# A change to a kernel

A Trainium2 kernel in Tile. Each change is traced through the code before it is run; then its result is given, and at the end why.

## The inputs

From the reference program:

~~~python
kernel_name = 'mk_conv_attn_hybrid_d2_conv_nchw256_8f0463'
~~~

The reference program's inputs, by name, type and shape:

~~~text
x: float32 [8, 256, 32, 32]
L0_conv_q_w: float32 [256, 256]
L0_conv_kv_w: float32 [512, 256]
L0_conv_proj_w: float32 [256, 256]
L0_conv_proj_b: float32 [256]
L0_conv_norm_w: float32 [256]
L0_conv_norm_b: float32 [256]
L0_conv_global_tokens: float32 [256]
L0_conv_ln1_w: float32 [1]
L0_conv_ln1_b: float32 [1]
L0_conv_gqk_w: float32 [512, 256]
L0_conv_gqk_b: float32 [512]
L0_conv_dconv_w: float32 [4, 256, 1, 3, 3]
L0_conv_dconv_b: float32 [4, 256]
L1_attn_Wq: float32 [256, 256]
L1_attn_bq: float32 [256]
L1_attn_Wk: float32 [256, 256]
L1_attn_bk: float32 [256]
L1_attn_Wv: float32 [256, 256]
L1_attn_bv: float32 [256]
L1_ffn_Wr: float32 [256, 8]
L1_ffn_br: float32 [8]
L1_ffn_W1: float32 [8, 256, 256]
L1_ffn_b1: float32 [8, 256]
L1_ffn_g1: float32 [8, 256]
L1_ffn_be1: float32 [8, 256]
L1_ffn_m1: float32 [8, 256]
L1_ffn_v1: float32 [8, 256]
L1_ffn_W2: float32 [8, 256, 256]
L1_ffn_b2: float32 [8, 256]
L1_ffn_g2: float32 [8, 256]
L1_ffn_be2: float32 [8, 256]
L1_ffn_m2: float32 [8, 256]
L1_ffn_v2: float32 [8, 256]
L1_ffn_Wo: float32 [8, 256, 256]
L1_ffn_bo: float32 [8, 256]
~~~

## The kernel

This version passes the check below. Parts that the changes do not touch are left out, as marked.

~~~python
from contextlib import ExitStack
from functools import partial
import concourse.bass as bass
import concourse.tile as tile
from concourse import mybir
from concourse._compat import with_exitstack
F32 = mybir.dt.float32
I32 = mybir.dt.int32
AF = mybir.ActivationFunctionType
ALU = mybir.AluOpType
AX = mybir.AxisListType
PSUM = bass.MemoryType.PSUM
DRAM = bass.MemoryType.DRAM
P = 128
C = 256
HW = 1024
# ... lines 17 to 20 left out
NK = 1426
# ... lines 22 to 42 left out
KEY_SLICES = [(0, 512), (512, 512), (1024, 402)]
# ... lines 44 to 46 left out
class Kit:
# ... lines 48 to 50 left out
    def tile(self, pool, shape, tag, bufs=None, slot=None):
        self.n += 1
        if slot is not None:
# ... lines 54 to 59 left out
    def layernorm(self, src, dst, n, eps, work, psum, affine=None):
        nc = self.nc
        for s0 in range(0, n, 512):
            w = min(512, n - s0)
            a, d = src[:, :, s0 : s0 + w], dst[:, :, s0 : s0 + w]
            mean = self.tile(psum, [P, 512], "sm")
# ... lines 66 to 75 left out
            var = self.tile(psum, [P, 512], "sm")
# ... lines 77 to 100 left out
            rb = self.tile(psum, [P, 512], "sm")
            nc.tensor.matmul(
                rb[:, : full * P], lhsT=self.ones, rhs=diag[:, :full, :].rearrange("p t q -> p (t q)"), start=True, stop=True
            )
            if full < len(tiles):
                nc.tensor.matmul(
                    rb[:, full * P : w], lhsT=self.ones[:tw, :], rhs=diag[:tw, full, :tw], start=True, stop=True
                )
            nc.vector.tensor_tensor(d, d, rb[:, None, :w].to_broadcast([P, 2, w]), ALU.mult)
            if affine is not None:
# ... lines 111 to 115 left out
def advance(gen, steps):
    for _ in range(steps):
        if next(gen, gen) is gen:
            return
def chain(*gens):
    for g in gens:
        yield from g
def layer0_general(tc, kit, nb, x, t1, consts, consts8, vecs, q_t, kv_t, proj_t, gqk_t):
    nc = tc.nc
    T = kit.tile
    with ExitStack() as ctx:
        wp = ctx.enter_context(tc.tile_pool(name="w0", bufs=1))
        work = ctx.enter_context(tc.tile_pool(name="work0", bufs=1))
# ... lines 129 to 138 left out
        con = T(wp, [P, K_END], "con")
        nc.scalar.dma_start(con, consts)
        kit.inv = T(wp, [P, P], "inv")
# ... lines 142 to 152 left out
        ident, grp, head = kit.ident, con[:, K_GRP : K_GRP + P], con[:, K_HEAD : K_HEAD + P]
# ... lines 154 to 163 left out
        nc.vector.tensor_tensor(
            glo,
            con[:, K_SEL : K_SEL + 16].rearrange("p (c h) -> p c h", c=2),
# ... lines 167 to 176 left out
        def project_and_convolve(b, m, acc):
            xp, c = xps[b], m % 2
            p = T(work, [P, NK], "p")
            for s0, w in KEY_SLICES:
                ps = T(psum, [P, 512], "sm")
                for k in range(2):
                    nc.tensor.matmul(
                        ps[:, :w],
                        lhsT=kvw[:, k, m * P : (m + 1) * P],
                        rhs=xp[:, k, s0 : s0 + w],
# ... lines 187 to 189 left out
                nc.scalar.copy(p[:, s0 : s0 + w], ps[:, :w])
# ... lines 191 to 217 left out
        def prepare_keys(b):
# ... lines 219 to 242 left out
            xp = xps[b] = T(work, [P, 2, NK], "xp", bufs=2)
            for k in range(2):
                nc.vector.tensor_scalar(
                    xp[:, k, 0:HW], xt[:, k, :], mu[:, k : k + 1], gr[:, k : k + 1], ALU.subtract, ALU.mult
                )
            yield
            img = xp[:, :, 0:HW].rearrange("p k (h w) -> p k h w", h=32)
            def level(s):
                n = SIDES[s]
                return xp[:, :, OFFS[s] : OFFS[s] + n * n].rearrange("p k (h w) -> p k h w", h=n)
# ... lines 253 to 255 left out
            flat = xp[:, :, OFFS[1] : OFFS[2]]
# ... lines 257 to 266 left out
            flat = xp[:, :, OFFS[2] : OFFS[3]]
            nc.gpsimd.tensor_tensor(
                flat, flat, con[:, None, K_S11 : K_S11 + 121].to_broadcast([P, 2, 121]), ALU.mult
# ... lines 270 to 280 left out
            flat = xp[:, :, OFFS[3] : NK]
            nc.vector.tensor_tensor(flat, flat, con[:, None, K_S5 : K_S5 + 25].to_broadcast([P, 2, 25]), ALU.mult)
            yield
            acc = ks[b] = T(work, [P, 2, NK], "acc", bufs=3)
            for m in range(2):
                yield from project_and_convolve(b, m, acc)
            yield from kit.layernorm(acc, acc, NK, 1e-5, work, psum, (vec[:, V_NW:], vec[:, V_NB:]))
        def prepare_values(b):
            acc = vs[b] = T(work, [P, 2, NK], "acc", bufs=3)
            for m in range(2):
                yield from project_and_convolve(b, 2 + m, acc)
            yield from kit.layernorm(acc, acc, NK, 1e-5, work, psum, (vec[:, V_NW:], vec[:, V_NB:]))
# ... lines 293 to 310 left out
        def global_token(b):
            keys = ks[b]
            pg = T(work, [HEADS, NK], "p")
            for s0, w in KEY_SLICES:
                ps = T(psum, [P, 512], "sm")
                for c in range(2):
                    nc.tensor.matmul(
                        ps[:HEADS, :w], lhsT=glo[:, c, :], rhs=keys[:, c, s0 : s0 + w], start=c == 0, stop=c == 1
                    )
                nc.vector.tensor_copy(pg[:, s0 : s0 + w], ps[:HEADS, :w])
# ... lines 321 to 353 left out
            for c in range(2):
                nc.tensor.matmul(
                    ps[:, c : c + 1], lhsT=own[:, c * P : (c + 1) * P], rhs=kit.ones[:HEADS, 0:1], start=True, stop=True
# ... lines 357 to 385 left out
            nc.vector.tensor_tensor(
                wk,
                con[:, None, K_I32 : K_I32 + DH].to_broadcast([P, 2, DH]),
# ... lines 389 to 484 left out
        def attend(n, background, steps):
# ... lines 486 to 488 left out
            for half in range(2):
# ... lines 490 to 501 left out
                for kc, (k0, w) in enumerate(KEY_CHUNKS):
# ... lines 503 to 510 left out
                    if late is not None:
# ... lines 512 to 572 left out
        for n in range(4 * nb):
# ... lines 574 to 582 left out
            if done is not None:
# ... lines 584 to 591 left out
                advance(background, 10**6)
        finish(*done)
class Flow:
    class Engine:
        def __init__(self, flow, name, eng):
            self.flow, self.name, self.eng = flow, name, eng
        def __getattr__(self, op):
            fn = getattr(self.eng, op)
            def call(*args, **kwargs):
                ins = fn(*args, **kwargs)
                self.flow.note(self.name, op, ins, args, kwargs)
                return ins
            if op != "matmul":
                return call
            def product(out, lhsT, rhs, **kwargs):
                if not self.flow.narrow(lhsT, rhs):
                    return call(out, lhsT=lhsT, rhs=rhs, **kwargs)
                for j in range(0, P, DH):
                    call(out[j : j + DH], lhsT=lhsT[:, j : j + DH], rhs=rhs, **kwargs)
            return product
    def __init__(self, tc, kit):
        nc = tc.nc
        self.tc, self.kit = tc, kit
        self.now = dict.fromkeys(("PE", "DVE", "ACT", "POOL", "SP"), 0.0)
        self.last = {}
        self.ready, self.read, self.writer, self.reader, self.slots, self.open = {}, {}, {}, {}, {}, set()
        self.pe = self.Engine(self, "PE", nc.tensor)
        self.ve = self.Engine(self, "DVE", nc.vector)
        self.act = self.Engine(self, "ACT", nc.scalar)
        self.pool = self.Engine(self, "POOL", nc.gpsimd)
        self.sp = self.Engine(self, "SP", nc.sync)
        self.threads = []
        self.held = set()
        self.cut = {}
        self.also = {}
        self.tiled = None
        self.columns = False
        self.left, self.served = [0.0, 0.0], 0.0
        self.credit, self.port = [0.0, 0.0], 0.0
    def tile(self, pool, shape, tag, bufs=1):
        slots = self.slots.setdefault(tag, [None] * bufs)
        own = tag in OWN
        i = min((i for i in range(bufs) if slots[i] not in self.held), key=lambda i: self.end(slots[i]))
        t = self.kit.tile(pool, shape, tag, bufs=bufs, slot=i if own else None)
        if own:
            self.held.add(t.name)
        self.ready[t.name] = self.end(slots[i])
        slots[i] = t.name
        if tag in BUFS:
            self.open.add(t.name)
        return t
    def drop(self, *tiles):
        self.held.difference_update(map(self.key, tiles))
    def vacant(self, tag):
        return any(name not in self.held for name in self.slots.get(tag, [None]))
    def end(self, name):
        if name in self.open:
            return NEVER
        return max(self.ready.get(name, 0.0), self.read.get(name, 0.0))
    def free(self, tag):
        return min(map(self.end, self.slots.get(tag, [None]) + self.slots.get(self.also.get(tag), [])))
    def cost(self, engine, op, out, ins):
# ... lines 654 to 662 left out
        if engine == "PE":
# ... lines 664 to 666 left out
            return c / {None: 1, "rows": 4, "columns": 4, "both": 4 if out.name[:2] == "pv" else 16}[self.tiling(ins)]
# ... lines 668 to 681 left out
    def narrow(self, lhsT, rhs):
        return self.columns and self.tiled is not None and tuple(lhsT.shape) == (P, P) and rhs.free_size() >= P
    @staticmethod
    def tiling(ins):
        rows, columns = ins[0].shape[0], ins[0].shape[-1]
        if rows == columns == DH:
            return "both"
        return "columns" if columns <= DH and rows > 8 else "rows" if rows == DH else None
    def note(self, engine, op, ins, args, kwargs):
        aps = [a for a in (*args, *kwargs.values()) if hasattr(a, "tensor") or hasattr(a, "space")]
        out = kwargs.get("out", args[0] if args else aps[0])
        srcs = [a for a in aps if a is not out]
        prev = self.last.get(engine)
        if prev is not None:
# ... lines 696 to 702 left out
        start = self.now[engine]
        names = [n for a in srcs for n in self.keys(a)]
        outs = self.keys(out)
        for n in (*names, *outs):
            if self.writer.get(n) != engine:
                start = max(start, self.ready.get(n, 0.0))
        for o in outs:
            if self.reader.get(o, engine) != engine:
                start = max(start, self.read.get(o, 0.0))
        cost = self.cost(engine, op, out, srcs)
        if engine == "PE":
            tiling = None if op == "transpose" else self.tiling(srcs)
            if tiling != self.tiled:
                cost += {None: 0.2, "rows": 0.2, "columns": 0.13, "both": 0.2}[tiling]
                self.tiled = tiling
        wide = [a for a in srcs if a.space != PSUM and a.free_size() > 4]
# ... lines 719 to 721 left out
        self.now[engine] = end = start + cost
        lag = 0.15
        if "dma" in op:
            both = out.space == DRAM and srcs[0].space == DRAM
            size = 4e-3 * out.shape[0] * out.free_size() if out.space != DRAM else 4e-3 * srcs[0].shape[0] * srcs[0].free_size()
            lag = self.transfer(engine, end, size * (0.0036 if engine == "POOL" else 0.0054 if both else 0.003))
        for n in {*outs, self.key(out)}:
            self.ready[n] = max(self.ready.get(n, 0.0), end + lag)
            self.writer[n] = "DMA" if "dma" in op else engine
        self.open.difference_update(names)
        for n in {*names, *map(self.key, srcs)}:
            self.read[n] = max(self.read.get(n, 0.0), end + lag)
            self.reader[n] = engine
    def transfer(self, queue, at, work):
        span = max(0.0, at - self.served)
        self.served = max(self.served, at)
        mine, other = queue == "POOL", queue != "POOL"
        left = self.left
        both = 2 * min(left)
        done = min(span, both) / 2
        for i in range(2):
            left[i] = max(0.0, left[i] - done - max(0.0, span - both))
        left[mine] += work
        return 2.2 + left[mine] + min(left[mine], left[other]) + self.served - at
    @staticmethod
    def key(a):
        return a.tensor.name if hasattr(a, "tensor") else a.name
    def split(self, tile, *columns):
        name = self.key(tile)
        self.cut[name] = (0, *columns, 1 << 30)
        for i in range(len(columns) + 1):
            self.ready[f"{name}/{i}"] = self.ready[name]
    def keys(self, a):
        name = self.key(a)
        cut = self.cut.get(name)
        if cut is None:
            return [name]
        return [f"{name}/{i}" for i in range(len(cut) - 1) if cut[i] < a.offset + a.free_size() and a.offset < cut[i + 1]]
    def spawn(self, gen, rank):
        thread = [gen, next(gen, None), rank]
        if thread[1] is not None:
            at = next((i for i, t in enumerate(self.threads) if t[2] > rank), len(self.threads))
            self.threads.insert(at, thread)
        return thread
    def runnable(self, need, rank=0):
        engine, tiles, tag = need
        if engine is None:
            return tiles()
        at = max([self.ready.get(n, 0.0) for t in tiles for n in self.keys(t)], default=0.0)
        pe = self.now["PE"]
        if engine == "PE":
            until = max(pe, self.free("sc") - 0.5)
            slot = self.free(tag) if tag is not None else 0.0
            return (
                not self.closed
                and (self.credit[rank >= FILLER] > 0 or pe < until - 0.5)
                and at + MARGIN <= until
                and slot <= until
            )
        now = self.now[engine]
        return now <= pe + AHEAD[engine] if at <= now + 0.3 else at <= pe + NEAR[engine]
    def resume(self, thread):
        pe = self.now["PE"]
        thread[1] = next(thread[0], None)
        if thread[1] is None:
            self.threads = [t for t in self.threads if t is not thread]
        self.credit[thread[2] >= FILLER] -= self.now["PE"] - pe
    def step(self, pace=None):
        self.closed = pace is None
        if pace is not None:
            for i in range(2):
                self.credit[i] = min(self.credit[i] + pace[i], CAP[i] * pace[i])
        while True:
            thread = next((t for t in self.threads if self.runnable(t[1], t[2])), None)
            if thread is None:
                return
            self.resume(thread)
    def finish(self, done):
        while not done():
            self.credit, self.closed = [1.0, 1.0], False
            thread = next((t for t in self.threads if t[1][0] is None and self.runnable(t[1])), None)
            self.resume(thread or min((t for t in self.threads if self.possible(t[1])), key=self.start))
    def start(self, thread):
        engine, tiles, tag = thread[1]
        at = max([self.ready.get(n, 0.0) for t in tiles for n in self.keys(t)], default=0.0)
        slot = self.free(tag) if tag is not None else 0.0
        return max(at, slot, self.now[engine]) + 0.3 * thread[2]
    def possible(self, need):
        return need[0] is not None and (need[2] is None or self.free(need[2]) < NEVER)
def attention(tc, kit, f, outer, ended, nb, consts, x, t1, t2, hn, bounds, vecs, q_t, kv_t, proj_t, gqk_t, wqk, wqkv, vecs1, w1_d, w1c, gate_d, wrc, vecs2, bnvec, w2_d, h2d, between, pre, held):
    nc = tc.nc
    with ExitStack() as ctx:
        l1, shared = outer
        wp = ctx.enter_context(tc.tile_pool(name="w0", bufs=1))
        work = ctx.enter_context(tc.tile_pool(name="work0", bufs=1))
        psum = ctx.enter_context(tc.tile_pool(name="psum0", bufs=1, space=PSUM))
        def T(pool, shape, tag, bufs=1):
            return f.tile(pool, shape, tag, bufs=bufs)
        def small():
            if f.also and f.free("sx") < min(map(f.end, f.slots.get("sm", [None]))):
# ... lines 822 to 825 left out
        def load_x(b):
            xi = T(between, [P, 2, HW], "xi")
            for k in range(2):
                f.sp.dma_start(xi[:, k, :], x[b, k * P : (k + 1) * P, :])
            return xi
# ... lines 831 to 846 left out
        con = kit.con
        ident, grp = kit.ident, con[:, K_GRP : K_GRP + P]
# ... lines 849 to 873 left out
        def mix():
# ... lines 875 to 879 left out
            ps = small()
# ... lines 881 to 901 left out
            ps = small()
# ... lines 903 to 931 left out
            ps = small()
# ... lines 933 to 938 left out
            ps = small()
# ... lines 940 to 950 left out
            ps = small()
# ... lines 952 to 970 left out
        todo, done, read, freed, key_parts, normalised = [], [], [2], [0], [0], [0]
        def pe(*tiles, tag=None):
            return "PE", tiles, tag
        def ve(*tiles):
            return "DVE", tiles, None
        def act(*tiles, tag=None):
            return "ACT", tiles, tag
        def pool(*tiles):
            return "POOL", tiles, None
        def sp(*tiles):
            return "SP", tiles, None
        def until(cond):
            return None, cond, None
        def source(xp, s0, w):
            xi, xl = xp
            return xi[:, :, s0 : s0 + w] if s0 < HW else xl[:, :, s0 - OFFS[2] : s0 - OFFS[2] + w]
        def halve(p, small_p, c, acc):
            yield pool(p[:, :HW])
            pm = p[:, :HW].rearrange("p (h w) -> p h w", h=32)
            t2 = T(work, [P, 32, 16], "pool")
            f.pool.tensor_tensor(t2, pm[:, :, 0::2], pm[:, :, 1::2], ALU.add)
            yield pool(t2)
            l2 = small_p.rearrange("p (h w) -> p h w", h=16)
            f.pool.tensor_tensor(l2, t2[:, 0::2, :], t2[:, 1::2, :], ALU.add)
            yield act(small_p)
            f.act.activation(
                acc[:, HW : OFFS[2]],
                small_p,
                AF.Identity,
                bias=db(c, 1),
                scale=mid[:, c * 4 + 1 : c * 4 + 2],
            )
            halved.append(acc)
        def maps(xp):
            for m in (2, 3, 0, 1):
                c = m % 2
                yield until(
                    lambda: min(read[0], len(halved)) >= len(todo) - 1 and len(todo) < (3 + 2 * max(freed[0], 2) if freed[0] else 5)
# ... lines 1009 to 1011 left out
                for s0, w in MAP_SLICES:
                    if s0 >= HW:
                        yield until(lambda: len(done) >= len(todo) - 1)
                        f.spawn(halve(p, p[:, HW : OFFS[2]], c, acc), 1)
                    src = source(xp, s0, w)
                    yield pe(src, tag="sm")
                    ps = small()
# ... lines 1019 to 1026 left out
                    f.act.activation(p[:, s0 : s0 + w], ps[:, :w], AF.Copy)
                    for s, n in enumerate(SIDES):
                        a, z = max(OFFS[s], s0), min(OFFS[s] + n * n, s0 + w)
                        if a < z:
                            f.act.activation(
                                acc[:, a:z],
                                ps[:, a - s0 : z - s0],
# ... lines 1034 to 1037 left out
                todo.append((c, p, acc))
# ... lines 1039 to 1041 left out
        pmaps = [T(pool_, [P, NK], f"map{i}") for i, pool_ in enumerate((between, work))]
        for t in pmaps:
            f.split(t, 512, HW)
        first, large, whole, pooled, asked, halved = {}, [], [], [], [], []
# ... lines 1046 to 1052 left out
                for i, tap in enumerate((0, 1, 2, 3, 5, 6, 7, 8)):
                    yield act(vec)
                    f.act.activation(rest[:, 8 * c + i, :], ident, AF.Copy, scale=dw(c, 0, tap))
        def first_maps(xp):
            for m in range(4):
                if m < 2:
                    p = T(work, [P, 4, 512], "pt", bufs=6).rearrange("p j q -> p (j q)")
                    acc = T(l1, [P, NK], "v") if m else T(work, [P, NK], "kn", bufs=3)
                else:
                    p = pmaps[m - 2]
                    acc = T(work, [P, NK], "acc", bufs=3)
                for t in (p, acc):
                    if t is not p or m < 2:
                        f.split(t, 512, HW)
                first[m] = p, acc
            for m, s0 in [(m, s0) for g in (0, 2) for s0 in (0, 512) for m in (g, g + 1)] + [(m, HW) for m in range(4)]:
                if s0 == HW:
                    yield until(lambda: pooled)
                    s0 = OFFS[2]
                w = min(512, NK - s0)
                c = m % 2
                p, acc = first[m]
                src = source(xp, s0, w)
                yield pe(src, tag="sm")
                ps = small()
                for k in range(2):
                    f.pe.matmul(
                        ps[:, :w],
                        lhsT=kvw[:, k, m * P : (m + 1) * P],
                        rhs=src[:, k, :],
                        start=k == 0,
                        stop=k == 1,
                    )
                small_levels = s0 > HW and m < 2
                f.act.activation(
                    ptail[:, m, s0 - HW : s0 - HW + w] if small_levels else p[:, s0 : s0 + w], ps[:, :w], AF.Copy
                )
                for s, n in enumerate(SIDES):
                    a, z = max(OFFS[s], s0), min(OFFS[s] + n * n, s0 + w)
                    if a < z and (m >= 2 or s):
                        f.act.activation(
                            acc[:, a:z],
                            ps[:, a - s0 : z - s0],
                            AF.Identity,
                            bias=db(c, s),
                            scale=mid[:, c * 4 + s : c * 4 + s + 1],
                        )
                if s0 == 512:
                    f.spawn(halve(p, ptail[:, m, :256] if m < 2 else p[:, HW : OFFS[2]], c, acc), 0)
                if (m, s0) == (3, 512):
                    large.append("maps")
                    f.spawn(first_keys(0), 1)
                    f.spawn(first_keys(1), 5)
            whole.append("maps")
        def first_keys(half):
            n = SIDES[0]
            middle, rest = first["diag"]
            for m in range(2):
                p, acc = first[m]
                pin = p[:, : n * n].rearrange("p (h w) -> p h w", h=n)
                yield pe(p[:, : n * n], middle, rest, tag="sm")
                ps = small()
                pout = ps.rearrange("p (h w) -> p h w", w=n)
                for i, tap in enumerate((4, 0, 1, 2, 3, 5, 6, 7, 8)):
                    dy, dx, y0, y1, x0, x1 = windows(tap, n)
                    y0, y1 = max(y0, 16 * half), min(y1, 16 * half + 16)
                    f.pe.matmul(
# ... lines 1120 to 1126 left out
                if ("keys", 1 - half) in large:
                    f.drop(p)
            large.append(("keys", half))
        def taps(c, s, p, acc, base=0):
            n, o = SIDES[s], OFFS[s]
            pin = p[:, o - base : o - base + n * n].rearrange("p (h w) -> p h w", h=n)
            pout = acc[:, o : o + n * n].rearrange("p (h w) -> p h w", h=n)
            for tap in range(9):
                if tap == 4:
                    continue
                dy, dx, y0, y1, x0, x1 = windows(tap, n)
                o_ap = pout[:, y0:y1, x0:x1]
                yield ve(pin[:, y0 + dy : y1 + dy, x0 + dx : x1 + dx], o_ap)
                f.ve.scalar_tensor_tensor(
                    o_ap, pin[:, y0 + dy : y1 + dy, x0 + dx : x1 + dx], dw(c, s, tap), o_ap, ALU.mult, ALU.add
                )
        def first_taps():
            for m in (2, 3):
                yield until(lambda: "maps" in large)
                yield from taps(m - 2, 0, *first[m])
                large.append(("values", m))
                read[0] += 1
            yield until(lambda: whole)
            for m in (0, 1, 2, 3):
                p, acc = first[m]
                for s in range(1, 4):
                    if s == 1:
                        yield until(lambda: acc in halved)
                    yield from taps(m % 2, s, *((ptail[:, m, :], acc, HW) if m < 2 else (p, acc)))
                whole.append(m)
            done.extend(first[m][1] for m in (2, 3, 0, 1))
        def convolve():
            for m in range(4, 4 * nb):
                yield until(lambda: len(todo) > m)
                c, p, acc = todo[m]
                for s in range(4):
                    if s == 1:
                        yield until(lambda: acc in halved)
                    yield from taps(c, s, p, acc)
                    read[0] += s == 0
                done.append(acc)
        def statistics(st, n, eps, mean=None):
            var = T(l1, [P, n], f"var{n}")
            dev = T(l1, [P, n], f"dev{n}")
            if mean is not None:
# ... lines 1172 to 1179 left out
        def by_tokens(accs, dst, k0):
# ... lines 1181 to 1183 left out
            for i in range(0, 4, 2):
                span = slice(chunks[i][0], sum(chunks[i + 1]))
                yield pe(*(acc[:, span] for acc in accs), tag="sm")
                ps = small()
# ... lines 1188 to 1204 left out
            shift = T(work, [P, 4], "tshift", bufs=3)
            f.ve.scalar_tensor_tensor(shift, mean, -0.5, r, ALU.mult, ALU.mult)
            for u, (_, w) in enumerate(chunks):
                yield act(shift)
                f.act.activation(
                    dst[:w, u, :], dst[:w, u, :], AF.Identity, bias=shift[:w, u : u + 1], scale=r[:w, u : u + 1]
                )
        def pool_levels(xi, xl):
            img = xi.rearrange("p k (h w) -> p k h w", h=32)
            def level(s):
                n = SIDES[s]
                return xl[:, :, OFFS[s] - OFFS[2] : OFFS[s] - OFFS[2] + n * n].rearrange("p k (h w) -> p k h w", h=n)
            for k in range(2):
                one, l3 = img[:, k], level(2)[:, k]
                yield pool(xi)
                t3 = T(work, [P, 32, 11], "pool")
                f.pool.tensor_tensor(t3, one[:, :, 0::3], one[:, :, 1::3], ALU.add)
                yield pool(t3)
                f.pool.tensor_tensor(t3[:, :, 0:10], t3[:, :, 0:10], one[:, :, 2::3], ALU.add)
                yield pool(t3)
                f.pool.tensor_tensor(t3[:, :, 1:11], t3[:, :, 1:11], one[:, :, 2::3], ALU.add)
                yield pool(t3)
                f.pool.tensor_tensor(l3, t3[:, 0::3, :], t3[:, 1::3, :], ALU.add)
                f.pool.tensor_tensor(l3[:, 0:10, :], l3[:, 0:10, :], t3[:, 2::3, :], ALU.add)
                yield pool(t3)
                f.pool.tensor_tensor(l3[:, 1:11, :], l3[:, 1:11, :], t3[:, 2::3, :], ALU.add)
                flat = xl[:, k, : OFFS[3] - OFFS[2]]
                f.pool.tensor_tensor(flat, flat, con[:, K_S11 : K_S11 + 121], ALU.mult)
            t5 = T(work, [P, 2, 32, 5], "pool")
            ends = [(i * 32 // 5, -(-(i + 1) * 32 // 5)) for i in range(5)]
            for i, (a, e) in enumerate(ends):
                yield ve(xi, t5)
                f.ve.tensor_reduce(t5[:, :, :, i], img[:, :, :, a:e], AX.X, ALU.add)
            yield ve(t5, xl)
            l5 = level(3)
            for i, (a, e) in enumerate(ends):
                f.ve.tensor_reduce(
                    l5[:, :, i, :], t5[:, :, a:e, :].rearrange("p k h w -> p k w h"), AX.X, ALU.add
                )
            flat = xl[:, :, OFFS[3] - OFFS[2] :]
            f.ve.tensor_tensor(flat, flat, con[:, None, K_S5 : K_S5 + 25].to_broadcast([P, 2, 25]), ALU.mult)
            pooled.append(True)
        def prepare(b):
            if b:
                yield until(lambda: len(asked) == 4)
            xi = xs.pop(b) if b in xs else load_x(b)
            st = T(work, [P, 2, 2, 6], "st")
            mv = T(work, [P, 2, 2], "mv")
            for k in range(2):
                yield ve(xi[:, k, :])
                for h in range(2):
                    f.ve.bn_stats(st[:, k, h, :], xi[:, k, h * 512 : (h + 1) * 512])
                f.ve.bn_aggr(mv[:, k, :], st[:, k, :, :].rearrange("p h s -> p (h s)"))
            mean, var = mv[:, :, 0], mv[:, :, 1]
            yield pe(mv, tag="sm")
            gm = small()
# ... lines 1261 to 1269 left out
            gv = small()
            f.pe.matmul(gv[:, 0:2], lhsT=grp, rhs=dev, start=True, stop=True)
            yield ve(gv)
            gr = T(work, [P, 2], "gr")
            rstd(gr, gv[:, 0:2], 1e-5)
            for k in range(2):
                yield ve(gr)
                f.ve.tensor_scalar(
                    xi[:, k, :], xi[:, k, :], mu[:, k : k + 1], gr[:, k : k + 1], ALU.subtract, ALU.mult
                )
            xl = T(work, [P, 2, NK - OFFS[2]], "xl")
            if b == 0:
                f.spawn(pool_levels(xi, xl), 2)
            else:
                yield from pool_levels(xi, xl)
            xp = xi, xl
            if b == 0:
                todo.extend([None] * 4)
                f.spawn(queries(b, xi), 3)
                yield from first_maps(xp)
            else:
                yield from maps(xp)
            if b:
                yield from queries(b, xi)
            made[0] += 1
        def queries(b, xi):
            for c in range(2):
                if b == 0:
                    qs[b, c] = T(work, [P, HW], "q", bufs=2)
                for half in range(2):
                    sl = slice(half * 512, half * 512 + 512)
                    q = T(work, [P, 512], "pool") if b else qs[b, c][:, sl]
                    yield pe(xi, q, tag="sm")
                    ps = small()
                    for k in range(2):
                        f.pe.matmul(
                            ps,
                            lhsT=qw[:, k, c].rearrange("p j d -> p (j d)"),
                            rhs=xi[:, k, sl],
                            start=k == 0,
                            stop=k == 1,
                        )
                    f.act.activation(q, ps, AF.Copy, scale=vec[:, V_NW + c : V_NW + c + 1])
                    if b:
                        f.sp.dma_start(hn[b][:, c, sl], q)
                    else:
                        asked.append((c, half))
        def fetch_queries():
            for b in range(1, nb):
                for c in range(2):
                    yield until(lambda: made[0] > b and turn[0] >= 2 * b - 1 + c)
                    q = qs[b, c] = T(work, [P, HW], "q", bufs=2)
                    f.sp.dma_start(q, hn[b][:, c])
        def value_tokens(b, g):
            if b == 0:
                yield until(lambda: {("values", 2), ("values", 3)}.issubset(large) if g < 2 else {2, 3}.issubset(whole))
            accs = done[4 * b : 4 * b + 2] if b else [first[m][1] for m in (2, 3)]
            vt = T(work, [P, 4, C], "vt", bufs=6)
            yield from by_tokens(accs, vt, 4 * g)
            if g == 2:
# ... lines 1330 to 1334 left out
        def key_tokens(b, g):
            if b == 0:
                yield until(lambda: ("keys", g) in large if g < 2 else {0, 1}.issubset(whole))
            accs = done[4 * b + 2 : 4 * b + 4] if b else [first[m][1] for m in (0, 1)]
            kt = T(between, [P, 4, C], "kt")
            yield from by_tokens(accs, kt, 4 * g)
            s0, w = KEY_SLICES[g]
            for c in range(2):
                if g == 0:
                    yield until(lambda: turn[0] >= 2 * b - 2 + c)
# ... lines 1345 to 1347 left out
                ps = small()
                for u, (_, tw) in enumerate(KEY_CHUNKS[4 * g : 4 * g + 4]):
                    f.pe.transpose(ps[:, u * P : u * P + tw], kt[:tw, u, c * P : (c + 1) * P], ident[:tw, :tw])
                f.act.activation(ks[b, c][:, s0 : s0 + w], ps[:, :w], AF.Copy)
            key_parts[0] += 1
        def keys_and_values(b):
            yield until(lambda: b == 0 or len(done) >= 4 * b + 2 and turn[0] >= 2 * b - 2)
            vts[b] = {}
            for g in range(3):
                f.spawn(value_tokens(b, g), 2)
            if b:
                yield until(lambda: len(vts[b]) == 3)
                freed[0] += 1
                yield until(lambda: len(done) >= 4 * b + 4)
            for g in range(3):
                yield from key_tokens(b, g)
            if b == 0:
                yield until(lambda: len(vts[b]) == 3)
# ... lines 1366 to 1422 left out
        def sums(n, pairs):
            for i in range(1, NKC // 2):
                yield until(lambda: len(pairs) > i)
# ... lines 1426 to 1430 left out
            yield until(lambda: normalised[0] == n)
            yield pe(pairs[0], tag="sm")
            total = small()
            for j in range(4):
                f.pe.matmul(
                    total[DH * j : DH * j + DH, :], lhsT=kit.ones[:, :DH], rhs=pairs[0][:, j, :], start=True, stop=True
# ... lines 1437 to 1439 left out
        def normalise(b, c, sl, total, n):
# ... lines 1441 to 1451 left out
            if c and sl.start:
                f.spawn(project(b), 1)
            yield act(two)
            f.act.activation(T(work, [P, 32, 1], "bin"), two, AF.Copy, accum_out=hi[:, column[n] : column[n] + 1])
        def project(b):
            if b == nb - 1:
                yield until(lambda: f.vacant("pt"))
                last = T(work, [P, 2, HW], "pt", bufs=6)
                f.sp.dma_start(last, x[b].rearrange("(k p) n -> p k n", p=P))
            for m in range(2):
                for half in range(2):
# ... lines 1463 to 1465 left out
                    ps = small()
# ... lines 1467 to 1482 left out
        def scale_tokens(src, n):
            tiles = n // P
            st = T(l1, [P, tiles, 6], f"st{tiles}")
            for g in range(0, tiles, 2):
                yield pe(src, tag="sm")
                ps = small()
# ... lines 1489 to 1497 left out
            for g in range(0, tiles, 4):
# ... lines 1499 to 1508 left out
                rb = small()
                f.pe.matmul(
                    rb[:, : m * P], lhsT=kit.ones, rhs=diag.rearrange("p t q -> p (t q)"), start=True, stop=True
# ... lines 1512 to 1516 left out
        def layer1():
            for b in range(nb):
                yield until(lambda: projected[0] > b and ready)
                t = T(l1, [P, 2, HW], "t")
                f.sp.dma_start(t, t1[b])
                yield from scale_tokens(t, HW)
                yield until(lambda: written[0] >= 4 * b)
                v = T(l1, [P, 8, C], "v")
                for g in range(4):
                    yield pe(t, tag="sm")
                    ps = small()
# ... lines 1528 to 1534 left out
                for n in range(4):
                    q = slice(n * C, n * C + C)
                    if n % 2 == 0:
                        y = T(l1, [P, 2, 512], "y")
                        for m in range(2):
                            yield pe(t, tag="sm")
                            ps = small()
# ... lines 1542 to 1551 left out
                    for g in range(4):
                        yield until(lambda: 16 * b + 4 * n + g < 4 * taken[0] + 6)
                        yield pe(y, tag="sm")
                        ps = small()
# ... lines 1556 to 1565 left out
                        p1.append(T(l1, [P, 2, C], "p1", bufs=6))
                        f.act.activation(p1[g], ps.rearrange("p (u c) -> p u c", u=2), AF.Exp, scale=SCALE1)
                    probabilities.append((b, q, p1, v))
        def outputs():
            for i in range(4 * nb):
                yield until(lambda: len(probabilities) > i)
                b, q, p1, v = probabilities[i]
                yield until(lambda: scaled[0] >= i - 1)
# ... lines 1574 to 1583 left out
                ps = small()
                f.pe.matmul(ps[:, :C], lhsT=kit.ones, rhs=s[:, 0, :], start=True, stop=True)
# ... lines 1586 to 1594 left out
                ps = small()
# ... lines 1596 to 1614 left out
                f.spawn(norm(b, q, res), 5)
# ... lines 1616 to 1619 left out
        def norm(b, q, o):
            yield from scale_tokens(o, C)
# ... lines 1622 to 1625 left out
        def centred(cm, src, width, dst):
            yield pe(src, cm, tag="sm")
            ps = small()
# ... lines 1629 to 1639 left out
        def weights1():
# ... lines 1641 to 1653 left out
            ps = small()
# ... lines 1655 to 1666 left out
            yield from centred(cm, g, C, gw)
# ... lines 1668 to 1674 left out
            ps = small()
# ... lines 1676 to 1687 left out
            yield from centred(cm, u0, 1, gu.unsqueeze(2))
            yield from centred(cm, wvr, C, wv)
# ... lines 1690 to 1703 left out
            for e in range(NE):
# ... lines 1705 to 1708 left out
                yield from centred(cm, we, C, wc)
# ... lines 1710 to 1713 left out
            yield from centred(cm, wr, NE, wrs)
            f.sp.dma_start(wrc, wrs)
            f.drop(wvr, cm, g)
            ready.append(True)
        gw, wv = (T(l1, [P, 2, C], tag) for tag in ("gw", "wv"))
        ready = []
# ... lines 1720 to 1722 left out
        def experts_ahead():
            yield until(lambda: made[0] == nb and key_parts[0] == 3 * nb)
# ... lines 1725 to 1728 left out
            x = T(between, [P, 2, 2, 512], "xi")
# ... lines 1730 to 1737 left out
            while True:
# ... lines 1739 to 1745 left out
                for layer in range(2):
                    out = T(work, [P, 2, 512], "acc", bufs=3)
                    for m in range(2):
                        if layer or m:
                            yield pe(h, tag="sm")
                        ps = small()
# ... lines 1752 to 1772 left out
                    fetch(t)
        def unit(b, c, sl, n, pairs):
            total = yield from sums(n, pairs)
            yield from normalise(b, c, sl, total, n)
        atts = {}
        f.spawn(chain(*map(keys_and_values, range(nb))), 2)
        f.spawn(first_diagonals(), 3)
        f.spawn(chain(first_taps(), convolve()), 7)
        f.spawn(fetch_queries(), 0)
        f.spawn(chain(*map(prepare, range(nb))), 4)
        f.finish(lambda: key_parts[0] > 0)
        f.spawn(chain(mix(), weights1(), outputs()), 5)
        f.spawn(layer1(), 6)
        aside = f.spawn(experts_ahead(), 8)
        f.columns = True
        order = [*range(8), NKC - 1, *range(8, NKC - 1)]
        steps = [
            (b, c, half, kc)
            for b in range(nb)
            for c in range(2)
            for half in range(2)
            for kc in order
            if kc < NKC - 1 or c + half == 0
        ]
        units = 0
        pts = {}
        for i in range(len(steps) + 1):
            if i < len(steps):
                b, c, half, kc = steps[i]
# ... lines 1802 to 1819 left out
            if i and steps[i - 1][3] < NKC - 1:
                b1, c1, half1, kc1 = steps[i - 1]
                if kc1 == 0:
# ... lines 1823 to 1825 left out
                    f.spawn(unit(b1, c1, sl1, units, pairs), 0)
                    units += 1
                f.finish(lambda: kc1 // 4 in vts[b1])
                values(b1, c1, kc1, pts[i - 1], pv)
                if kc1 % 2:
                    f.drop(pts[i - 1])
                    add(kc1, pts.pop(i - 1), pts[i - 2])
                    pairs.append(pts.pop(i - 2))
                if kc1 == NKC - 2:
                    u = 2 * c1 + half1
                    tail_values(b1, u, pv)
                    pairs.append(pts.pop(i - 1))
                    tail_add(u, pairs[-1])
                    f.finish(lambda: projected[0] >= b1)
                    f.act.activation(atts[b1, c1][:, sl1], pv, AF.Copy)
            if i < len(steps):
                f.step((PACE, PACE1))
        f.columns = False
        f.finish(lambda: projected[0] == nb)
        f.finish(lambda: aside[1] is None)
        f.also.clear()
        f.finish(lambda: f.free("sx") < NEVER)
def layer1_general(tc, kit, nb, t1, t2, hn, wqkv, vecs1):
    nc = tc.nc
    T = kit.tile
    with ExitStack() as ctx:
        wp = ctx.enter_context(tc.tile_pool(name="w1", bufs=1))
        work = ctx.enter_context(tc.tile_pool(name="work1", bufs=1))
        psum = ctx.enter_context(tc.tile_pool(name="psum1", bufs=2, space=PSUM))
        def load(b):
            t = T(work, [P, 2, HW], "t", bufs=2)
            nc.sync.dma_start(t, t1[b])
            return t
# ... lines 1859 to 1861 left out
        kit.inv = T(wp, [P, P], "inv")
# ... lines 1863 to 1866 left out
        def before(b):
            h = hs[b] = T(work, [P, 2, HW], "h")
            yield from kit.layernorm(ts[b], h, HW, 1e-5, work, psum)
        def after(b):
            h = T(work, [P, 2, HW], "hn")
            yield from kit.layernorm(ts[b], h, HW, 1e-5, work, psum)
# ... lines 1873 to 1880 left out
        for b in range(nb):
# ... lines 1882 to 1908 left out
            if b + 1 < nb:
                gens.append(before(b + 1))
# ... lines 1911 to 1954 left out
            for qt in range(8):
# ... lines 1956 to 1959 left out
                if late is not None:
# ... lines 1961 to 1969 left out
def experts(tc, kit, nb, t2, hn, h2d, w1c, w2_d, wo_d, bnvec, bo_d, gate_d, wrc, consts8, gtd, out, f, outer, ended, early, pre, held):
    with ExitStack() as ctx:
        l1, shared = outer
        wp = ctx.enter_context(tc.tile_pool(name="w2", bufs=1))
# ... lines 1974 to 2008 left out
        def gates():
# ... lines 2010 to 2020 left out
            yield "PE", (featsum,), "sm"
# ... lines 2022 to 2044 left out
            for half in range(2):
                yield "PE", (gate,), "sm"
# ... lines 2047 to 2053 left out
            for m in range(2):
                for half in range(2):
                    sl = slice(half * 512, half * 512 + 512)
                    yield "PE", (gt,), "sm"
# ... lines 2058 to 2060 left out
            gated.append(added)
# ... lines 2062 to 2064 left out
        def bank():
            return T(psum, [P, 512], "bank", bufs=4)
        def half(dst, wt, e, src, s, c, m):
            ps = bank()
# ... lines 2069 to 2103 left out
        def products(banks, w, s, h, t, begin, end):
            a11, a12, a22 = blocks(w)
            for bank, place, lhs, rhs in (
# ... lines 2107 to 2113 left out
            ):
                f.pe.matmul(
                    banks[bank][:, place * C : place * C + C],
# ... lines 2117 to 2119 left out
                    stop=end and (begin or place == 1 or bank == 1),
# ... lines 2121 to 2135 left out
        def flush():
            while late:
                late.pop()()
        def layer7(e, w, s, src, t, first, tag, bufs, then):
            banks = [bank() for _ in range(4)]
# ... lines 2141 to 2146 left out
            late.append(relu)
# ... lines 2148 to 2189 left out
        f.spawn(gates(), 7)
# ... lines 2191 to 2193 left out
        def skip():
            nonlocal n1, n2
            while n1 in pre:
                n1 += 1
            while n2 in pre and n2 < n1:
# ... lines 2199 to 2212 left out
        for _ in range(NE):
            f.step((PACE2, PACE2))
            if held["todo"] or max(f.ready[f.key(a)] for a in (w1[0], xs[0])) <= f.now["PE"]:
                break
        for i in held["todo"]:
            xs[i // NE], usual = held["x"][i // NE], xs.get(i // NE)
# ... lines 2219 to 2223 left out
            if usual is None:
                del xs[i // NE]
            pre.add(i)
        while not gated and n2 < NSTAGED:
# ... lines 2228 to 2281 left out
        while n3 < total:
# ... lines 2283 to 2317 left out
):
    nc = tc.nc
    nb = x.shape[0]
    kit = Kit(nc)
    T = kit.tile
    cpool = ctx.enter_context(tc.tile_pool(name="const", bufs=1))
    dram = ctx.enter_context(tc.tile_pool(name="dram", bufs=1, space=DRAM))
    con = kit.con = T(cpool, [P, K_HEAD], "con")
    nc.scalar.dma_start(con, consts[:, :K_HEAD])
    kit.ident = con[:, K_ID : K_ID + P]
    kit.ones = con[:, K_ONE : K_ONE + P]
    kit.mhalf = T(cpool, [P, 1], "mhalf")
# ... lines 2330 to 2340 left out
    with tc.tile_pool(name="between", bufs=1) as between, ExitStack() as early:
# ... lines 2342 to 2344 left out
        ended, pre, held = [0], set(), {"w": {}, "todo": []}
# ... lines 2346 to 2360 left out
def check(tc, kit, bounds, flag):
    nc = tc.nc
    T = kit.tile
    with tc.tile_pool(name="chk", bufs=1) as work, tc.tile_pool(name="pchk", bufs=1, space=PSUM) as psum:
# ... lines 2365 to 2369 left out
        nc.tensor.matmul(ps, lhsT=kit.ones, rhs=tot, start=True, stop=True)
# ... lines 2371 to 2373 left out
def _constants():
    import numpy as np
    p = np.arange(P)
    con = np.zeros((P, K_END), np.float32)
    con[:, K_ID : K_ID + P] = np.eye(P)
    con[:, K_GRP : K_GRP + P] = (p[:, None] // 8 == p[None] // 8) / 8.0
    con[:, K_HEAD : K_HEAD + P] = p[:, None] // DH == p[None] // DH
    con[:, K_ONE : K_ONE + P] = 1.0
    con[:, K_I32 : K_I32 + DH] = p[:, None] % DH == np.arange(DH)[None]
    for c in range(2):
        con[p, K_SEL + 8 * c + 4 * c + p // DH] = 1.0
    for n, col in ((11, K_S11), (5, K_S5)):
        size = [-(-(i + 1) * 32 // n) - i * 32 // n for i in range(n)]
        one = np.array([np.float32(1.0 / s) for s in size], np.float32)
        con[:, col : col + n * n] = np.outer(one, one).reshape(1, -1)
# ... lines 2389 to 2392 left out
    return con, con8
def _layout(i):
    import numpy as np
    con, con8 = _constants()
# ... lines 2397 to 2416 left out
    arrays = {
        "x": x.reshape(x.shape[0], C, HW),
        "consts": con,
# ... lines 2420 to 2436 left out
def kernel(**inputs):
    import concourse.bacc as _bacc
    from concourse.bass_utils import run_bass_kernel_spmd as _run
    nc = _bacc.Bacc("TRN2", target_bir_lowering=False, num_devices=1, dynamic_dma_scratch_size=1024)
    arrays, args = {}, []
    for name, a in _layout(inputs).items():
        arrays[f"in_{name}_dram"] = a
        args.append(nc.dram_tensor(f"in_{name}_dram", a.shape, mybir.dt.from_np(a.dtype), kind="ExternalInput").ap())
    nb = arrays["in_x_dram"].shape[0]
    args.append(nc.dram_tensor("out_0_dram", (nb, C, HW), F32, kind="ExternalOutput").ap())
# ... lines 2447 to 2450 left out
~~~

## The check

Each version is built for the chip and then run in the instruction-level simulator with its race detector on. The run must end, and the outputs must be finite and agree with the reference within bounds. A version can fail by a data race, a semaphore race, a deadlock, NaN or inf, wrong values, a read of memory that it has not written, or a refusal by the build. The simulator fills memory that was never written with NaN and refuses most reads of bytes that still belong to an earlier tile. Tile gives a tile its slot at its first write; tiles of one tag take their slots in the order in which the code first writes them, while other ready work may be reordered; a deadlock over slots is found when the kernel is built.

## Change 1, to the kernel above

~~~diff
--- before.py
+++ after.py
@@ -604,6 +604,7 @@
             if op != "matmul":
                 return call
             def product(out, lhsT, rhs, **kwargs):
+                self.flow.warm(out, lhsT, rhs)
                 if not self.flow.narrow(lhsT, rhs):
                     return call(out, lhsT=lhsT, rhs=rhs, **kwargs)
                 for j in range(0, P, DH):
@@ -621,6 +622,7 @@
         self.pool = self.Engine(self, "POOL", nc.gpsimd)
         self.sp = self.Engine(self, "SP", nc.sync)
         self.threads = []
+        self.keep = None
         self.held = set()
         self.cut = {}
         self.also = {}
@@ -743,6 +745,20 @@
             left[i] = max(0.0, left[i] - done - max(0.0, span - both))
         left[mine] += work
         return 2.2 + left[mine] + min(left[mine], left[other]) + self.served - at
+    def warm(self, out, *srcs):
+        if self.keep is None or self.free("sm") > self.now["PE"]:
+            return
+        at = max(self.ready.get(n, 0.0) for a in srcs for n in self.keys(a) if self.writer.get(n) != "PE")
+        for o in self.keys(out):
+            at = max(at, self.read.get(o, 0.0), self.ready.get(o, 0.0) * (self.writer.get(o) != "PE"))
+        if at - self.now["PE"] < 1.8:
+            return
+        bank, self.keep = self.keep, None
+        t = bank()
+        self.open.discard(t.name)
+        while at - self.now["PE"] > 1.3:
+            self.pe.matmul(t[:, :C], lhsT=self.kit.ones, rhs=self.kit.con[:, :C], start=True, stop=True)
+        self.keep = bank
     @staticmethod
     def key(a):
         return a.tensor.name if hasattr(a, "tensor") else a.name
@@ -984,7 +1000,12 @@
         def source(xp, s0, w):
             xi, xl = xp
             return xi[:, :, s0 : s0 + w] if s0 < HW else xl[:, :, s0 - OFFS[2] : s0 - OFFS[2] + w]
+        pooling = []
+        def hold():
+            yield until(lambda: not pooling)
+            pooling.append(True)
         def halve(p, small_p, c, acc):
+            yield from hold()
             yield pool(p[:, :HW])
             pm = p[:, :HW].rearrange("p (h w) -> p h w", h=32)
             t2 = T(work, [P, 32, 16], "pool")
@@ -992,6 +1013,7 @@
             yield pool(t2)
             l2 = small_p.rearrange("p (h w) -> p h w", h=16)
             f.pool.tensor_tensor(l2, t2[:, 0::2, :], t2[:, 1::2, :], ALU.add)
+            pooling.clear()
             yield act(small_p)
             f.act.activation(
                 acc[:, HW : OFFS[2]],
@@ -1217,6 +1239,7 @@
             for k in range(2):
                 one, l3 = img[:, k], level(2)[:, k]
                 yield pool(xi)
+                yield from hold()
                 t3 = T(work, [P, 32, 11], "pool")
                 f.pool.tensor_tensor(t3, one[:, :, 0::3], one[:, :, 1::3], ALU.add)
                 yield pool(t3)
@@ -1228,8 +1251,10 @@
                 f.pool.tensor_tensor(l3[:, 0:10, :], l3[:, 0:10, :], t3[:, 2::3, :], ALU.add)
                 yield pool(t3)
                 f.pool.tensor_tensor(l3[:, 1:11, :], l3[:, 1:11, :], t3[:, 2::3, :], ALU.add)
+                pooling.clear()
                 flat = xl[:, k, : OFFS[3] - OFFS[2]]
                 f.pool.tensor_tensor(flat, flat, con[:, K_S11 : K_S11 + 121], ALU.mult)
+            yield from hold()
             t5 = T(work, [P, 2, 32, 5], "pool")
             ends = [(i * 32 // 5, -(-(i + 1) * 32 // 5)) for i in range(5)]
             for i, (a, e) in enumerate(ends):
@@ -1243,6 +1268,7 @@
                 )
             flat = xl[:, :, OFFS[3] - OFFS[2] :]
             f.ve.tensor_tensor(flat, flat, con[:, None, K_S5 : K_S5 + 25].to_broadcast([P, 2, 25]), ALU.mult)
+            pooling.clear()
             pooled.append(True)
         def prepare(b):
             if b:
@@ -1298,6 +1324,8 @@
                     qs[b, c] = T(work, [P, HW], "q", bufs=2)
                 for half in range(2):
                     sl = slice(half * 512, half * 512 + 512)
+                    if b:
+                        yield from hold()
                     q = T(work, [P, 512], "pool") if b else qs[b, c][:, sl]
                     yield pe(xi, q, tag="sm")
                     ps = small()
@@ -1312,6 +1340,7 @@
                     f.act.activation(q, ps, AF.Copy, scale=vec[:, V_NW + c : V_NW + c + 1])
                     if b:
                         f.sp.dma_start(hn[b][:, c, sl], q)
+                        pooling.clear()
                     else:
                         asked.append((c, half))
         def fetch_queries():
@@ -1784,7 +1813,7 @@
         f.spawn(chain(mix(), weights1(), outputs()), 5)
         f.spawn(layer1(), 6)
         aside = f.spawn(experts_ahead(), 8)
-        f.columns = True
+        f.columns, f.keep = True, small
         order = [*range(8), NKC - 1, *range(8, NKC - 1)]
         steps = [
             (b, c, half, kc)
@@ -1840,7 +1869,7 @@
                     f.act.activation(atts[b1, c1][:, sl1], pv, AF.Copy)
             if i < len(steps):
                 f.step((PACE, PACE1))
-        f.columns = False
+        f.columns, f.keep = False, None
         f.finish(lambda: projected[0] == nb)
         f.finish(lambda: aside[1] is None)
         f.also.clear()
~~~

### Trace

1. Hunks in order.
 - `product`: calls `self.flow.warm(out, lhsT, rhs)` before every `f.pe.matmul`.
 - `Flow.__init__`: `self.keep = None`.
 - New `warm`: filler matmuls into a tile from `bank()`, that is `small()`, tag "sm" or "sx".
 - New `pooling` list and `hold()`, a lock around the SBUF tag "pool" (bufs 1).
 - `halve`: takes the lock before t2 and clears it after l2.
 - `pool_levels`: a lock per k around t3, and one around t5.
 - `queries`: for b > 0 a lock around q [P,512].
 - Main loop: `f.keep` becomes `small` before the steps and None after them.

2. `warm`, first guard. `if self.keep is None or self.free("sm") > self.now["PE"]: return`. Before the main loop and in later stages keep is None, so nothing changes there. Does the filler recurse? Its own `self.pe.matmul` enters `product`, then `warm`, but `bank, self.keep = self.keep, None` comes first, so the inner call returns. `self.keep = bank` restores it.

3. Can `max(...)` run over nothing? The generator covers keys of `lhsT` and `rhs` whose writer is not "PE". Matmul sources lie in SBUF, and the Trainium skill's PSUM page says TensorE writes PSUM only, so no source has "PE" as writer; an unwritten name gives None, which also counts. `keys` returns at least the name or the parts that the columns meet. Nonempty.

4. Does the while loop end? `at - now > 1.3` repeats a matmul whose `note` moves `now["PE"]` by a positive cost. `at` would be endless only if `ready[out]` were NEVER, from a tile whose slot is still open. In that case the unchanged `note` would already set `start` to NEVER for the real matmul and wreck the model. For an out last written by PE the product with False drops the term. With at = now + 3, the fillers stop once the gap is at most 1.3.

5. Slot question: `ps = small()` happens, then the first `f.pe.matmul(ps...)` calls warm, which makes t. Is t written before ps a slot deadlock? Tile assigns slots at first write, so t goes first and ps second. t's last access is the last filler, before ps's first write, so t's release depends on nothing later. The guard `self.free("sm") <= now` found a slot that is neither open nor busy while ps itself counts as open. With two slots, other tile A live and ps unwritten: t takes the free one, releases it, ps takes it. No cycle.

6. Mid-group case: `for k in range(2)` with k = 1 and a late source. ps is written and live in one slot; t needs another, and the guard asks for one that is not open. A tile leaves `open` at its first read, so it may still have reads to come. Could t wait on such a reader? Yes, but a reader on DVE or ACT is another thread's ordinary continuation, and t's wait closes a cycle only if that reader needs, itself or through its engine's issue order, PE work issued behind t's first write. Any other thread's `small()` in the same window already has that shape. The bodies of several such threads, such as `normalise`, are left out, so this residual cannot be settled from print. Nothing printed shows a reader of that kind.

7. Accumulation bits. The filler uses `start=True` into t, a different tile from ps or pv. The Trainium skill's PSUM page says a first matmul clears bits only in the bank that it writes, over the quadrants it touches. Each small tile is used as [P,512] fp32, 2 KiB, one bank, and live tiles never share one. An interrupted group keeps its bits. When ps later takes t's bank, its own start clears what the filler set.

8. Operand legality. `kit.ones` is [P,128] and `kit.con[:, :C]` is 256 columns. `con` has K_HEAD columns, holding at least ident, grp and ones of 128 each, so 256 fits; all are loaded by `nc.scalar.dma_start(con, consts[:, :K_HEAD])`. Output 256 fp32 is 1 KiB. With `columns` True and `tiled` not None, `narrow` is true: shape (P, P), 256 >= P. Four calls go to `out[j : j + DH]` at partitions 0, 32, 64, 96, distinct column tiles with one row span of 128. The row-tile collision named in the PSUM page does not arise.

9. t is never read. `self.open.discard(t.name)` keeps it from blocking the model's slot, and its `ready` is the filler's end plus lag. The bytes are finite. The next writer of the slot is PE again, or waits by Tile's release. The final `f.finish(lambda: f.free("sx") < NEVER)` sees no open filler.

10. Lock atomicity. `hold` yields `until(lambda: not pooling)`, and then appends. `step` and `finish` test a condition and resume that same thread at once, with nothing between; the second waiter is tested again after the append. `spawn` runs only up to the `until`. Exclusive.

11. Lock trips. b = 0: `halve` for m = 0 holds, waits on `pool(p[:, :HW])`, writes t2, waits, writes l2, clears; then the next. `pool_levels` k = 0: hold, t3, two adds, l3 adds, clear; k = 1 the same; hold, t5, `f.ve` reductions, clear, `pooled.append(True)`. Does a holder wait for another holder? Its inner yields are `pool`, `ve` and `pe(..., tag="sm")` only, never `until`. `first_maps` waits for `pooled` without the lock. No cycle.

12. `queries`, b = 1: hold, q made, `pe(xi, q, tag="sm")`, matmuls, activation, DMA of q out, clear: four trips, each balanced. For b = 0 neither hold nor clear occurs; its `else` appends to `asked`. A `halve` left from `maps` waits at most one such trip. `pooling.clear()` is always reached by the holder. The last read of each tile is issued before the clear, so the next "pool" first write comes later in code.

13. Does `finish` still find a thread for `min`? While the lock is taken its holder has an engine need; `possible` wants `free("sm") < NEVER`, and fillers are never open. The set is not emptied by the lock.

14. Names: `hold` uses `until`, defined just above; `small` exists before `f.keep` takes it; `C` is a module constant. No SBUF or PSUM tag is added, so space is unchanged.

15. Weighing: no certain fault. The riskiest access is the filler's write to an "sm" or "sx" bank between a tile's creation and its first write; it is closed by the `free("sm")` guard and by t having no reader. What remains is a slot cycle through left-out readers or the changed interleaving. The forecast is a pass.

Verdict before the run: it passes the check (chance of passing: 83 in 100).

### Result

The version passed the check. It also gave the right result on a Trainium2 chip.

## Why change 1 passed

A near version deadlocked:

~~~text
DeadlockException: Deadlock detected!
Tile xi_251_584 (needed by I-585, InstDMACopy from kernel.py::601) is waiting for a slot of tag 'xi' of pool 'between' (bufs=1); all of that tag's slots are held by xi_162_241.
Tile pool_205_364 (needed by I-365, InstTensorTensor from kernel.py::601) is waiting for a slot of tag 'pool' of pool 'work0' (bufs=1); all of that tag's slots are held by pool_204_361.
If the tiles on a line above must be live at the same time, raise bufs= for their tag or give some of them another tag.
  line 2450, in kernel: with tile.TileContext(nc) as tc:
~~~

From that version to this one (the hunks that bear on the fault; 9 others are left out):

~~~diff
--- before.py
+++ after.py
@@ -985,5 +1001,10 @@
             xi, xl = xp
             return xi[:, :, s0 : s0 + w] if s0 < HW else xl[:, :, s0 - OFFS[2] : s0 - OFFS[2] + w]
+        pooling = []
+        def hold():
+            yield until(lambda: not pooling)
+            pooling.append(True)
         def halve(p, small_p, c, acc):
+            yield from hold()
             yield pool(p[:, :HW])
             pm = p[:, :HW].rearrange("p (h w) -> p h w", h=32)
@@ -993,4 +1014,5 @@
             l2 = small_p.rearrange("p (h w) -> p h w", h=16)
             f.pool.tensor_tensor(l2, t2[:, 0::2, :], t2[:, 1::2, :], ALU.add)
+            pooling.clear()
             yield act(small_p)
             f.act.activation(
@@ -1222,4 +1240,5 @@
                 one, l3 = img[:, k], level(2)[:, k]
                 yield pool(xi)
+                yield from hold()
                 t3 = T(work, [P, 32, 11], "pool")
                 f.pool.tensor_tensor(t3, one[:, :, 0::3], one[:, :, 1::3], ALU.add)
@@ -1233,6 +1252,8 @@
                 yield pool(t3)
                 f.pool.tensor_tensor(l3[:, 1:11, :], l3[:, 1:11, :], t3[:, 2::3, :], ALU.add)
+                pooling.clear()
                 flat = xl[:, k, : OFFS[3] - OFFS[2]]
                 f.pool.tensor_tensor(flat, flat, con[:, K_S11 : K_S11 + 121], ALU.mult)
+            yield from hold()
             t5 = T(work, [P, 2, 32, 5], "pool")
             ends = [(i * 32 // 5, -(-(i + 1) * 32 // 5)) for i in range(5)]
@@ -1248,4 +1269,5 @@
             flat = xl[:, :, OFFS[3] - OFFS[2] :]
             f.ve.tensor_tensor(flat, flat, con[:, None, K_S5 : K_S5 + 25].to_broadcast([P, 2, 25]), ALU.mult)
+            pooling.clear()
             pooled.append(True)
         def prepare(b):
@@ -1302,4 +1325,6 @@
                 for half in range(2):
                     sl = slice(half * 512, half * 512 + 512)
+                    if b:
+                        yield from hold()
                     q = T(work, [P, 512], "pool") if b else qs[b, c][:, sl]
                     yield pe(xi, q, tag="sm")
@@ -1316,4 +1341,5 @@
                     if b:
                         f.sp.dma_start(hn[b][:, c, sl], q)
+                        pooling.clear()
                     else:
                         asked.append((c, half))
~~~

The easiest place to break is tag "pool" of `work0`, bufs=1, shared by t2 of `halve`, t3 and t5 of `pool_levels`, and q of `queries`. `halve` writes t2, yields at `yield pool(t2)`, and only afterwards issues the t2 read that makes l2. A second generator resumed at that yield can issue its own first "pool" write on the same Pool queue. That write waits for t2's slot, while the read that would free it stands behind it in the program order that `note` gives each engine's instructions.

The near version has no `hold()`. Its message shows this shape: `pool_205_364`, needed by I-365, an InstTensorTensor, waits for the slot held by `pool_204_361`. Which two generators own them is not named; two `halve` threads, or one and `pool_levels`, are likely. The wait of `xi_251_584` on `xi_162_241` is likely downstream.

Here `yield until(lambda: not pooling)` followed at once by `pooling.append(True)` admits one user. `pooling.clear()` comes after the last access of t2, t3, t5 and q has been issued. A holder yields only engine needs, so it never waits for another holder. The deciding rule is the message's one slot per tag, together with the code's issue order. The starting kernel has no lock either and passes, so the near version's failure also depends on its issue order, which the 9 left-out hunks may set; no run shown adds the lock alone.

The trace in hindsight. The forecast was right. Steps 10 to 12 decided it: exclusive lock, no nested wait, and a clear after each tile's last access. Step 12's "four trips" recounts as 2 values of c times 2 halves. Step 5 assumed two "sm" slots, a count not printed. Step 8 rests on the printed slices of `con` for ident, grp and ones, although the offsets themselves are left out. Step 6 left open a slot cycle through left-out readers; the build finished, so that doubt is settled for this schedule. The trace closed the lock's own risks but did not spell out the cycle that the lock prevents. The chip run also gave the right result.

To carry over. When generators that yield between a tile's first write and its last read share a tag with bufs=1, and the code's issue order is kept on each engine's queue, check that no other generator can issue a first write of that tag in between, ahead of the read that would free the slot, and that any lock is released only after the last access has been issued.
